# A change to a kernel

A Trainium2 kernel in Tile for eight cores. Each change is traced through the code before it is run; then its result is given, and at the end why.

## The inputs

From the reference program:

~~~python
kernel_name = 'mk_seq_postln_d1_jaxref_r8_a663a2'
~~~

The reference program's inputs, by name, type and shape, before any split over the cores:

~~~text
L0_attn_x: bfloat16 [1, 2048, 256]
L0_attn_Wq: bfloat16 [256, 256]
L0_attn_Wkv_down: bfloat16 [256, 64]
L0_attn_Wk_up: bfloat16 [64, 256]
L0_attn_Wv_up: bfloat16 [64, 256]
L0_ffn_gate_w: bfloat16 [16, 256]
L0_ffn_w1: bfloat16 [16, 176, 256]
L0_ffn_w2: bfloat16 [16, 256, 176]
L0_ffn_w3: bfloat16 [16, 176, 256]
L0_ffn_sw1: bfloat16 [352, 256]
L0_ffn_sw2: bfloat16 [256, 352]
L0_ffn_sw3: bfloat16 [352, 256]
~~~

## The kernel

This version passes the check below.

~~~python
import numpy as np
import ml_dtypes
import concourse.bass as bass
import concourse.tile as tile
from concourse import mybir
BF = mybir.dt.bfloat16
F32 = mybir.dt.float32
FR = mybir.dt.float32r
U32 = mybir.dt.uint32
ACT = mybir.ActivationFunctionType
ALU = mybir.AluOpType
ALL = [list(range(8))]
AXES = ("core_a", "core_b", "hbm")
SHIFT = 80.0
def input_shard_spec():
    return {
        "L0_attn_Wq": (None, AXES),
        "L0_attn_Wk_up": (None, AXES),
        "L0_attn_Wv_up": (None, AXES),
        "L0_ffn_w1": (AXES, None, None),
        "L0_ffn_w2": (AXES, None, None),
        "L0_ffn_w3": (AXES, None, None),
        "L0_ffn_sw1": (AXES, None),
        "L0_ffn_sw2": (None, AXES),
        "L0_ffn_sw3": (AXES, None),
    }
def _rope_table():
    freqs = 1.0 / 10000.0 ** (np.arange(0, 12, 2, dtype=np.float32) / 12)
    emb = np.arange(2048, dtype=np.float32)[:, None] * freqs[None, :].astype(np.float32)
    c, s = np.cos(emb), np.sin(emb)
    t = np.zeros((2048, 32), np.float32)
    t[:, :4] = 1.0
    t[:, 4:16:2] = c
    t[:, 5:16:2] = c
    t[:, 18:24] = -s
    t[:, 26:32] = s
    return np.ascontiguousarray(t.reshape(16, 128, 32).transpose(1, 0, 2))
L_MIN = 1e-25
L_MAX = 1e25
def _selectors():
    e = np.zeros((3, 8, 128), np.int64)
    for r in range(8):
        e[0, r], e[1, r] = r, 8 + r
        e[2, r, 0:48], e[2, r, 48:96], e[2, r, 96:128] = r, 8 + r, 16
    e = e.reshape(-1)
    return (e[None, :] == np.arange(17)[:, None]).astype(ml_dtypes.bfloat16)
def kernel(tc, ins, outs):
    nc = tc.nc
    x = ins["L0_attn_x"]
    out = outs[0].rearrange("b s d -> (b s) d")
    xf = x.rearrange("b s d -> (b s) d")
    rope_d = nc.inline_tensor(_rope_table(), name="ropetab")
    sel_d = nc.inline_tensor(_selectors(), name="seltab")
    g_dram = [nc.dram_tensor(f"g_dram{i}", [16, n], BF) for i, n in enumerate((128, 64))]
    with (
        tc.sbuf_pool(name="const", bufs=1) as cp,
        tc.sbuf_pool(name="work", bufs=2) as wp,
        tc.sbuf_pool(name="pbuf", bufs=8) as ppool,
        tc.psum_pool(name="ps_s", bufs=3) as ps_s,
        tc.psum_pool(name="ps_o", bufs=2) as ps_o,
        tc.psum_pool(name="ps_m", bufs=2) as ps_m,
        tc.psum_pool(name="ps_y", bufs=1) as ps_y,
        tc.manual_schedule(engines={mybir.EngineType.PE, mybir.EngineType.Activation, mybir.EngineType.SP, mybir.EngineType.Pool, mybir.EngineType.DVE}),
    ):
        xT = cp.tile([128, 2, 2048], BF, name="xT")
        wd = cp.tile([128, 2, 64], BF, name="wd")
        nc.sync.dma_start(out=wd[:], in_=ins["L0_attn_Wkv_down"].rearrange("(h p) l -> p h l", p=128))
        wu = cp.tile([64, 64], BF, name="wu")
        nc.scalar.dma_start(out=wu[:, 0:32], in_=ins["L0_attn_Wk_up"][:, :])
        nc.scalar.dma_start(out=wu[:, 32:64], in_=ins["L0_attn_Wv_up"][:, :])
        wall = cp.tile([128, 2, 96], BF, name="wall")
        wlo = cp.tile([128, 2, 64], BF, name="wlo")
        nc.sync.dma_start_transpose(out=xT[:, :, 0:512], in_=xf[0:512, :])
        nc.scalar.dma_start(out=wall[:, :, 0:32], in_=ins["L0_attn_Wq"].rearrange("(h p) c -> p h c", p=128))
        rope = cp.tile([128, 16, 32], F32, name="rope")
        nc.sync.dma_start(out=rope[:, 0:4, :], in_=rope_d[:, 0:4, :])
        nc.sync.dma_start_transpose(out=xT[:, :, 512:1024], in_=xf[512:1024, :])
        nc.sync.dma_start(out=rope[:, 4:16, :], in_=rope_d[:, 4:16, :])
        for j in (2, 3):
            nc.sync.dma_start_transpose(out=xT[:, :, 512 * j:512 * j + 512], in_=xf[512 * j:512 * j + 512, :])
        nat = {}
        for nm, snm in (("w1", "sw1"), ("w3", "sw3")):
            t = cp.tile([128, 3, 256], BF, name=nm + "n")
            tl = cp.tile([12, 256], BF, name=nm + "l")
            w = ins["L0_ffn_" + nm]
            sh = ins["L0_ffn_" + snm]
            nc.sync.dma_start(out=t[:, 0:2, :], in_=w[:, 0:128, :].rearrange("e p d -> p e d"))
            nc.sync.dma_start(out=t[0:48, 2, :], in_=w[0, 128:176, :])
            nc.sync.dma_start(out=t[48:96, 2, :], in_=w[1, 128:176, :])
            nc.sync.dma_start(out=t[96:128, 2, :], in_=sh[0:32, :])
            nc.sync.dma_start(out=tl[:], in_=sh[32:44, :])
            nat[nm] = (t, tl)
        w2n = cp.tile([128, 2, 396], BF, name="w2n")
        for h in range(2):
            src = ins["L0_ffn_w2"][:, 128 * h:128 * h + 128, :].rearrange("e p i -> p e i")
            nc.sync.dma_start(out=w2n[:, h, 0:256].rearrange("p (e i) -> p e i", e=2), in_=src[:, :, 0:128])
            nc.sync.dma_start(out=w2n[:, h, 256:352].rearrange("p (e i) -> p e i", e=2), in_=src[:, :, 128:176])
        nc.sync.dma_start(out=w2n[:, :, 352:396], in_=ins["L0_ffn_sw2"].rearrange("(h p) i -> p h i", p=128))
        gw = cp.tile([16, 256], BF, name="gw")
        nc.sync.dma_start(out=gw[:], in_=ins["L0_ffn_gate_w"][:, :])
        pid = nc.sync.partition_id()
        xo = [cp.tile([n, 256], BF, name=f"xo{i}") for i, n in enumerate((128, 64, 64))]
        for t, (t0, n) in zip(xo, ((0, 128), (1024, 64), (1536, 64))):
            v = xf[t0:t0 + 8 * n, :].rearrange("(r p) d -> r p d", r=8)
            nc.sync.dma_start(out=t[:], in_=v[bass.ds(pid, 1)].rearrange("o p d -> (o p) d"))
        sel = cp.tile([17, 3072], BF, name="sel")
        nc.sync.dma_start(out=sel[:], in_=sel_d[:, :])
        idb = cp.tile([128, 128], BF, name="idb")
        idf = cp.tile([128, 128], F32, name="idf")
        nc.gpsimd.memset(idb[:], 1.0)
        nc.gpsimd.affine_select(idb[:], idb[:], pattern=[[-1, 128]], compare_op=ALU.is_equal, fill=0.0, base=0, channel_multiplier=1)
        qk = cp.tile([128, 16, 4, 64], BF, name="qk")
        nc.gpsimd.memset(qk[:, :, :, 48:64], 0.0)
        nc.gpsimd.memset(qk[:, :, 0:2, 48:49], -SHIFT)
        nc.gpsimd.memset(qk[:, :, 2:4, 48:50], 1.0)
        va = cp.tile([128, 16, 98], FR, name="va")
        vz = cp.tile([128, 49], F32, name="vz")
        nc.gpsimd.memset(vz[:], 0.0)
        nc.gpsimd.memset(vz[:, 16:17], 1.0)
        for h in range(2):
            nc.gpsimd.tensor_copy(va[:, :, 49 * h + 16:49 * h + 49], vz[:, 16:49].unsqueeze(1).broadcast_to([128, 16, 33]))
        nc.gpsimd.tensor_copy(idf[:], idb[:])
        iota = cp.tile([128, 16], F32, name="iota")
        nc.gpsimd.iota(iota[:], pattern=[[1, 16]], base=0, channel_multiplier=0, allow_small_or_imprecise_dtypes=True)
        eps = cp.tile([128, 1], F32, name="eps")
        nc.gpsimd.memset(eps[:], 1e-5)
        dummy = cp.tile([128, 1], F32, name="dummy")
        mhalf = cp.tile([128, 1], F32, name="mhalf")
        nc.gpsimd.memset(mhalf[:], -0.5)
        gt = cp.tile([17, 64], BF, name="gt")
        gb = [cp.tile([128, 3, 8, n], BF, name=f"gb{i}") for i, n in enumerate((128, 64))]
        for i in range(2):
            nc.gpsimd.memset(gb[i][96:128, 2], 0.5)
        floor = cp.tile([49, 1], F32, name="floor")
        nc.gpsimd.tensor_tensor(floor[:], idf[0:49, 16:17], idf[0:49, 48:49], ALU.add)
        nc.gpsimd.tensor_scalar(floor[:], floor[:], 1e-30, None, ALU.mult)
        okc = cp.tile([128, 3], F32, name="okc")
        nc.gpsimd.memset(okc[:], 0.0)
        ones = cp.tile([128, 16], F32, name="ones")
        nc.gpsimd.memset(ones[:], 1.0)
        wz = cp.tile([128, 512], BF, name="wz")
        nc.vector.memset(wz[:], 0.0)
        def warm(count, cols=512):
            wps = ps_y.tile([128, 512], F32, name="wps", tag="y")
            for _ in range(count):
                nc.tensor.matmul(wps[:, 0:cols], wz[:, 0:128], wz[:, 0:cols], start=True, stop=True)
        def fold_weights():
            warm(5)
            pd = ps_m.tile([64, 256], BF, name="pd", tag="m")
            for h in range(2):
                nc.tensor.transpose(pd[:, 128 * h:128 * h + 128], wd[:, h, :], idb[:])
            warm(3)
            wdT = cp.tile([64, 256], BF, name="wdT")
            nc.vector.tensor_copy(wdT[:], pd[:])
            pf = ps_m.tile([128, 2, 64], F32, name="pf", tag="m")
            for h in range(2):
                nc.tensor.matmul(pf[:, h, :], wdT[:, 128 * h:128 * h + 128], wu[:], start=True, stop=True)
            warm(2)
            nc.vector.tensor_copy(wall[:, :, 32:96], pf[:])
            nc.vector.tensor_tensor(wlo[:], pf[:], wall[:, :, 32:96], ALU.subtract)
        pending = []
        def flush():
            todo = pending[:]
            pending.clear()
            for fn in todo:
                fn()
        qT = cp.tile([128, 2048], BF, name="qT")
        kT = cp.tile([128, 2048], BF, name="kT")
        def qkv(j):
            js = slice(4 * j, 4 * j + 4)
            pq = ps_m.tile([128, 4, 96], F32, name="pq", tag="m")
            for i in range(4):
                for h in range(2):
                    xt = xT[:, h, 512 * j + 128 * i:512 * j + 128 * i + 128]
                    nc.tensor.matmul(pq[:, i, :], xt, wall[:, h, :], start=h == 0, stop=False)
                    nc.tensor.matmul(pq[:, i, 32:96], xt, wlo[:, h, :], start=False, stop=h == 1)
            nc.scalar.copy(va[:, js, :].rearrange("p t (h c) -> p t h c", h=2)[:, :, :, 0:16], pq[:, :, 64:96].rearrange("p t (h c) -> p t h c", h=2))
            pending.append(lambda: rotate(j, pq))
        def rotate(j, pq):
            js = slice(4 * j, 4 * j + 4)
            src = pq[:, :, 0:64].rearrange("p t (h c) -> p t h c", h=4)
            a = wp.tile([128, 4, 4, 16], F32, name="ra")
            b = wp.tile([128, 4, 4, 16], F32, name="rb")
            tab = rope[:, js, :].unsqueeze(2)
            nc.vector.tensor_tensor(a[:], src, tab[:, :, :, 0:16].broadcast_to([128, 4, 4, 16]), ALU.mult)
            nc.vector.tensor_tensor(b[:, :, :, 0::2], src[:, :, :, 1::2], tab[:, :, :, 16:24].broadcast_to([128, 4, 4, 8]), ALU.mult)
            nc.vector.tensor_tensor(b[:, :, :, 1::2], src[:, :, :, 0::2], tab[:, :, :, 24:32].broadcast_to([128, 4, 4, 8]), ALU.mult)
            nc.vector.tensor_tensor(a[:], a[:], b[:], ALU.add)
            nc.vector.tensor_copy(qk[:, js, :, 0:16], a[:])
            nc.vector.tensor_tensor(qk[:, js, 0:2, 16:32], a[:, :, 0:2, :], qk[:, js, 0:2, 0:16], ALU.subtract)
            nc.vector.tensor_tensor(qk[:, js, 2:4, 32:48], a[:, :, 2:4, :], qk[:, js, 2:4, 0:16], ALU.subtract)
            dup = nc.scalar.copy if j == 0 else nc.vector.tensor_copy
            dup(qk[:, js, 0:2, 32:48], qk[:, js, 0:2, 0:16])
            dup(qk[:, js, 2:4, 16:32], qk[:, js, 2:4, 0:16])
        def qk_turn(j):
            pr = ps_m.tile([128, 2, 512], BF, name="pr", tag="m")
            for s in (1, 0):
                for i in range(4):
                    nc.tensor.transpose(pr[:, s, 128 * i:128 * i + 128], qk[:, 4 * j + i, 2 * s:2 * s + 2].rearrange("p h c -> p (h c)"), idb[:])
            def evac():
                nc.vector.tensor_copy(kT[:, 512 * j:512 * j + 512], pr[:, 1, :])
                (nc.scalar.copy if j == 0 else nc.vector.tensor_copy)(qT[:, 512 * j:512 * j + 512], pr[:, 0, :])
            pending.append(evac)
        o_send = [cp.tile([n, 8, 34], F32, name=f"o_send{i}") for i, n in enumerate((128, 64, 64))]
        o_recv = [cp.tile([n, 8, 34], F32, name=f"o_recv{i}") for i, n in enumerate((128, 64, 64))]
        class Block:
            def __init__(self, j):
                self.j = j
                self.groups = [[(4 * j + 1, 0, 384, 128), (4 * j + 3, 384, 128, 384)], [(4 * j + 2, 0, 256, 256)]]
                self.groups += [[(kb, 0, 512, 0)] for kb in range(4 * j, -1, -1)]
                self.count = [0, 0]
                self.total = 2 * (4 * j + 4)
                self.po = None
            def scores(self, g):
                j = self.j
                width = sum(s[2] for s in g)
                s_ps = [ps_s.tile([128, 512], F32, name="s_ps", tag="s") for _ in range(2)]
                for kb, off, w, qo in g:
                    for h in range(2):
                        nc.tensor.matmul(
                            s_ps[h][:, off:off + w],
                            kT[64 * h:64 * h + 50, 128 * kb:128 * kb + 128],
                            qT[64 * h:64 * h + 50, 512 * j + qo:512 * j + 512],
                            start=True, stop=True, tile_position=(64 * h, 0),
                        )
                ps = []
                for h in range(2):
                    p_sb = ppool.tile([128, 512], FR, name="p_sb", tag="p")
                    nc.scalar.activation(p_sb[:, 0:width], s_ps[h][:, 0:width], ACT.Exp, scale=0.25)
                    if g[0][0] >= 4 * j:
                        seg = p_sb[:].rearrange("p (s c) -> p s c", c=128)[:, 0:4:3, :] if len(g) == 2 else p_sb[:, 0:128].unsqueeze(1)
                        nc.gpsimd.affine_select(seg, seg, pattern=[[0, len(g)], [1, 128]], compare_op=ALU.is_ge, fill=0.0, base=0, channel_multiplier=-1)
                    ps.append(p_sb)
                return ps
            def values(self, g, ps):
                if self.po is None:
                    self.po = [ps_o.tile([49, 512], F32, name="po", tag="o") for _ in range(2)]
                for kb, off, w, qo in g:
                    for h in range(2):
                        for z in range(2):
                            nc.tensor.matmul(
                                self.po[z][:, qo:512],
                                va[64 * z:64 * z + 64, kb, 17 * h:17 * h + 49],
                                ps[h][64 * z:64 * z + 64, off:off + w],
                                start=self.count[z] == 0, stop=self.count[z] == self.total - 1,
                                tile_position=(64 * z, 0), skip_group_check=True,
                            )
                            self.count[z] += 1
            def evacuate(self):
                self.oa = wp.tile([49, 512], F32, name="oa")
                parts = [slice(0, 256), slice(256, 512)] if self.j == 3 else [slice(0, 512)]
                for c in parts:
                    nc.scalar.activation(self.oa[:, c], self.po[0][:, c], ACT.Identity, bias=floor[:])
                def join(c):
                    nc.vector.tensor_tensor(self.oa[:, c], self.oa[:, c], self.po[1][:, c], ALU.add)
                for c in parts:
                    pending.append(lambda c=c: join(c))
            def turn(self):
                j = self.j
                n = 128 if j < 2 else 64
                m = 512 // n
                ot = ps_m.tile([n, m, 64], F32, name="ot", tag="m")
                for i in range(m):
                    nc.tensor.transpose(ot[:, i, 0:49], self.oa[:, n * i:n * i + n], idf[0:49, 0:49])
                dst = o_send[max(j - 1, 0)][:, (4 * j if j < 2 else 0):(4 * j + 4 if j < 2 else 8), :].rearrange("p s (h c) -> p s h c", h=2)
                src = ot[:].rearrange("p s (h c) -> p s h c", h=2)[:, :, :, 0:17]
                pending.append(lambda: nc.vector.tensor_copy(dst, src))
        def exchange(i):
            with tc.collective(replica_groups=ALL, shared_outs=[o_recv[i][:]], sems=1) as cc:
                (recv,) = cc.sems
                blocks[i + 1].turn()
                flush()
                inc = cc.remote_dma_broadcast_einops(o_recv[i][:], o_send[i][:], remote_sem=recv, rearrange="R p S f -> S p R f")
                cc.wait_inc(recv, inc, acquire=[o_recv[i][:]])
        s13 = cp.tile([128, 2, 2, 396], BF, name="s13")
        s2 = cp.tile([128, 3, 256], BF, name="s2")
        s2l = cp.tile([12, 256], BF, name="s2l")
        w13 = cp.tile([128, 8, 2, 2, 396], BF, name="w13")
        w2T = cp.tile([128, 8, 3, 256], BF, name="w2T")
        w2L = cp.tile([96, 256], BF, name="w2L")
        gT = cp.tile([128, 2, 16], BF, name="gT")
        w13L = cp.tile([128, 2, 2, 8, 12], BF, name="w13L")
        def turn_w13(k):
            t, tl = nat[("w1", "w3")[k]]
            pw = ps_m.tile([128, 2, 512], BF, name="pw", tag="m")
            for h in range(2):
                for c in range(3):
                    nc.tensor.transpose(pw[:, h, 128 * c:128 * c + 128], t[:, c, 128 * h:128 * h + 128], idb[:])
                nc.tensor.transpose(pw[:, h, 384:396], tl[:, 128 * h:128 * h + 128], idb[0:12, 0:12])
            pending.append(lambda: nc.scalar.copy(s13[:, k], pw[:, :, 0:396]))
        def turn_w2():
            pw = ps_m.tile([128, 4, 256], BF, name="pw2", tag="m")
            for h in range(2):
                for c in range(3):
                    nc.tensor.transpose(pw[:, c, 128 * h:128 * h + 128], w2n[:, h, 128 * c:128 * c + 128], idb[:])
                nc.tensor.transpose(pw[0:12, 3, 128 * h:128 * h + 128], w2n[:, h, 384:396], idb[:])
            pending.append(lambda: nc.vector.tensor_copy(s2[:], pw[:, 0:3, :]))
            pending.append(lambda: nc.vector.tensor_copy(s2l[:], pw[0:12, 3, :]))
        def gather_w2():
            pg = ps_m.tile([128, 2, 16], BF, name="pg", tag="m")
            for h in range(2):
                nc.tensor.transpose(pg[:, h, :], gw[:, 128 * h:128 * h + 128], idb[0:16, 0:16])
            nc.vector.tensor_copy(gT[:], pg[:])
            with tc.collective(replica_groups=ALL, shared_outs=[w2T[:], w2L[:]], sems=1) as cc:
                (recv,) = cc.sems
                inc = cc.remote_dma_broadcast_einops(w2T[:].rearrange("p r c d -> p r (c d)"), s2[:].rearrange("p c d -> p (c d)"), remote_sem=recv, repeat="R p f -> S p R f")
                inc += cc.remote_dma_broadcast_einops(w2L[:], s2l[:], remote_sem=recv, repeat="R p f -> S (R p) f")
                cc.wait_inc(recv, inc, acquire=[w2T[:], w2L[:]])
        def gather_w13():
            with tc.collective(replica_groups=ALL, shared_outs=[w13[:]], sems=1) as cc:
                (recv,) = cc.sems
                inc = cc.remote_dma_broadcast_einops(w13[:].rearrange("p r a h c -> p r (a h c)"), s13[:].rearrange("p a h c -> p (a h c)"), remote_sem=recv, repeat="R p f -> S p R f")
                cc.wait_inc(recv, inc, acquire=[w13[:]])
        def leftover_w13():
            nc.gpsimd.tensor_copy(w13L[:], w13[:, :, :, :, 384:396].rearrange("p r k h c -> p k h r c"))
        def layernorm(dst, src, n, later=False, root=False):
            st = wp.tile([128, 6], F32, name="st")
            nc.vector.bn_stats(st[0:n], src)
            mv = wp.tile([128, 2], F32, name="mv")
            nc.vector.bn_aggr(mv[0:n], st[0:n])
            rs = wp.tile([128, 1], F32, name="rs")
            if root:
                nc.scalar.activation(rs[0:n], mv[0:n, 1:2], ACT.Sqrt, bias=eps[0:n])
                nc.vector.reciprocal(rs[0:n], rs[0:n])
            else:
                ve = wp.tile([128, 1], F32, name="ve")
                nc.vector.tensor_scalar(ve[0:n], mv[0:n, 1:2], 1e-5, None, ALU.add)
                nc.gpsimd.tensor_tensor(rs[0:n], ve[0:n], mhalf[0:n], ALU.pow)
            fin = lambda: nc.vector.tensor_scalar(dst, src, mv[0:n, 0:1], rs[0:n], ALU.subtract, ALU.mult)
            pending.append(fin) if later else fin()
        def w13c(k, c, h):
            return w13[:, c % 8, k, h, 128 * (c // 8):128 * (c // 8) + 128] if c < 24 else w13L[:, k, h].rearrange("p r c -> p (r c)")
        class Piece:
            def __init__(self, i):
                self.i, self.n = i, (128, 64, 64)[i]
                n = self.n
                self.base = (0, 1024, 1536)[i]
                self.x1 = cp.tile([n, 256], F32, name=f"x1_{i}")
                self.xh = cp.tile([128, 2, n], BF, name=f"xh_{i}")
                self.hT = cp.tile([128, 25, n], BF, name=f"hT_{i}")
                self.fs = cp.tile([n, 256], BF, name=f"fs_{i}")
                self.fr = cp.tile([n, 8, 256], BF, name=f"fr_{i}")
                self.xl = cp.tile([128, 2, n], BF, name=f"xl_{i}")
                self.y = None
            def norm(self):
                n, i = self.n, self.i
                o = o_recv[i][:].rearrange("p r (h c) -> p r h c", h=2)
                xr = wp.tile([n, 256], F32, name=f"xr{i}", bufs=1)
                rl = wp.tile([n, 8, 2, 1], F32, name=f"rl{i}", bufs=1)
                nc.vector.reciprocal(rl[:], o[:, :, :, 16:17])
                nc.vector.tensor_tensor(xr[:].rearrange("p (r h c) -> p r h c", r=8, h=2), o[:, :, :, 0:16], rl[:].broadcast_to([n, 8, 2, 16]), ALU.mult)
                nc.vector.tensor_tensor(xr[:], xr[:], xo[i][:], ALU.add)
                layernorm(self.x1[:], xr[:], n, True)
            def count(self):
                n, i = self.n, self.i
                l = o_recv[i][:].rearrange("p r (h c) -> p (r h) c", h=2)[:, :, 16]
                ge = wp.tile([n, 16], F32, name="ge", bufs=1)
                nc.vector.tensor_scalar(ge[:], l, L_MIN, None, ALU.is_ge)
                nc.vector.scalar_tensor_tensor(ge[:], l, L_MAX, ge[:], ALU.is_le, ALU.mult, accum_out=okc[0:n, i:i + 1])
            def turn(self):
                n = self.n
                px = ps_m.tile([128, 2, 128], F32, name="px", tag="m")
                for h in range(2):
                    nc.tensor.transpose(px[:, h, 0:n], self.x1[:, 128 * h:128 * h + 128], idf[0:n, 0:n])
                def evac():
                    nc.vector.tensor_copy(self.xh[:], px[:, :, 0:n])
                    nc.vector.tensor_tensor(self.xl[:], px[:, :, 0:n], self.xh[:], ALU.subtract)
                pending.append(evac)
            def gate(self):
                n, i = self.n, self.i
                pl = ps_m.tile([n, 16], F32, name="pl", tag="m")
                k = 0
                for t in (self.xh, self.xl):
                    for h in range(2):
                        nc.tensor.matmul(pl[:], t[:, h, :], gT[:, h, :], start=k == 0, stop=k == 3)
                        k += 1
                pending.extend(self.pick(pl))
            def pick(self, pl):
                n, i = self.n, self.i
                m8 = wp.tile([n, 8], F32, name=f"m8{i}", bufs=1)
                self.nm = wp.tile([n, 1], F32, name=f"nm{i}", bufs=1)
                self.eg = wp.tile([n, 16], F32, name=f"eg{i}", bufs=1)
                self.se = wp.tile([n, 1], F32, name=f"se{i}", bufs=1)
                self.mk = wp.tile([n, 16], F32, name=f"mk{i}", bufs=1)
                i8 = wp.tile([n, 8], U32, name=f"i8{i}", bufs=1)
                fi = wp.tile([n, 2], F32, name=f"fi{i}", bufs=1)
                lg = wp.tile([n, 16], F32, name=f"lg{i}", bufs=1)
                self.lg = lg
                mk = self.mk
                return [
                    lambda: nc.vector.tensor_copy(lg[:], pl[:]),
                    lambda: nc.vector.max(m8[:], lg[:]),
                    lambda: nc.vector.tensor_scalar(self.nm[:], m8[:, 0:1], -1.0, None, ALU.mult),
                    lambda: nc.vector.max_index(i8[:], m8[:], lg[:]),
                    lambda: nc.vector.tensor_copy(fi[:], i8[:, 0:2]),
                    lambda: nc.vector.tensor_scalar(mk[:], iota[0:n], fi[:, 0:1], None, ALU.is_equal),
                    lambda: nc.vector.scalar_tensor_tensor(mk[:], iota[0:n], fi[:, 1:2], mk[:], ALU.is_equal, ALU.add),
                ]
            def gate_exp(self):
                nc.scalar.activation(self.eg[:], self.lg[:], ACT.Exp, bias=self.nm[:], accum_out=self.se[:])
            def gates(self):
                n, i = self.n, self.i
                re = wp.tile([n, 1], F32, name=f"re{i}", bufs=1)
                nc.vector.reciprocal(re[:], self.se[:])
                nc.vector.tensor_scalar(self.mk[:], self.mk[:], re[:], 0.5, ALU.mult, ALU.mult)
                self.g = wp.tile([n, 17], BF, name=f"g{i}", bufs=1)
                nc.vector.memset(self.g[:, 16:17], 0.5)
                nc.vector.tensor_tensor(self.g[:, 0:16].rearrange("p (w r) -> p r w", w=2), self.eg[:].rearrange("p (r w) -> p r w", w=2), self.mk[:].rearrange("p (r w) -> p r w", w=2), ALU.mult)
            def gate_turn(self):
                n, i = self.n, self.i
                pgt = ps_m.tile([17, n], BF, name="pgt", tag="m")
                nc.tensor.transpose(pgt[:], self.g[:], idb[0:n, 0:n])
                pending.append(lambda: nc.vector.tensor_copy(gt[:], pgt[:]) if i == 2 else self.spread(pgt))
            def spread(self, pgt):
                n, i = self.n, self.i
                gs = wp.tile([16, n], BF, name=f"gs{i}", bufs=1)
                nc.vector.tensor_copy(gs[:], pgt[0:16, :])
                nc.sync.dma_start(out=g_dram[i][:, :], in_=gs[:])
                gd = g_dram[i][:, :].rearrange("(w r) t -> w r t", w=2)
                nc.sync.dma_start(out=gb[i][:, 0:2], in_=gd.unsqueeze(0).broadcast_to([128, 2, 8, n]))
                for w in range(2):
                    nc.sync.dma_start(out=gb[i][48 * w:48 * w + 48, 2], in_=gd[w].unsqueeze(0).broadcast_to([48, 8, n]))
            def spread_pe(self, z):
                n = self.n
                pg = ps_s.tile([128, 8, n], F32, name="pgb", tag="s")
                for c in range(8):
                    nc.tensor.matmul(pg[:, c, :], sel[:, 128 * (8 * z + c):128 * (8 * z + c) + 128], gt[:], start=True, stop=True)
                hT = self.hT[:, 8 * z:8 * z + 8, :]
                gs = wp.tile([128, 8, n], BF, name="gsp", bufs=2)
                nc.scalar.copy(gs[:], pg[:])
                pending.append(lambda: nc.vector.tensor_tensor(hT, hT, gs[:], ALU.mult))
            def up(self, cs, tail, u3_m=False, copy=False, tanh=False):
                n, i = self.n, self.i
                per = (512 if tail else 256) // n
                m = 96 if cs[0] == 24 else 128
                nn = len(cs)
                tanh = tanh or not tail
                if tail:
                    u1 = ps_s.tile([128, per, n], F32, name="u1", tag="s")[0:m, 0:nn]
                    u3 = ps_m.tile([128, per, n], F32, name="u3", tag="m") if u3_m else ps_o.tile([128, per, n], F32, name="u3", tag="o")
                    u3 = u3[0:m, 0:nn]
                else:
                    u = ps_m.tile([128, 2, per, n], F32, name="u", tag="m")
                    u1, u3 = u[0:m, 0, 0:nn], u[0:m, 1, 0:nn]
                for k, u in ((0, u1), (1, u3)):
                    for c in cs:
                        for h in range(2):
                            nc.tensor.matmul(u[:, c - cs[0], :], w13c(k, c, h), self.xh[:, h, :], start=h == 0, stop=h == 1)
                hT = self.hT[0:m, cs[0]:cs[0] + nn, :]
                th = wp.tile([128, per, n], BF, name=f"th{tail}{i}", bufs=3 if tail else 2)[0:m, 0:nn]
                nc.scalar.activation(th, u1, ACT.Tanh if tanh else ACT.Silu, scale=0.5 if tanh else 1.0)
                gain = 2.0 if m == 128 and not tanh else 0.5 if m == 96 and tanh else 1.0
                if copy:
                    t3 = wp.tile([128, per, n], BF, name=f"t3{i}", bufs=2)[0:m, 0:nn]
                    nc.scalar.activation(t3, u3, ACT.Copy, scale=gain)
                    u3, gain = t3, 1.0
                def combine():
                    uu = th
                    if tanh:
                        uu = wp.tile([128, per, n], BF, name=f"uu{tail}{i}", bufs=2)[0:m, 0:nn]
                        nc.vector.scalar_tensor_tensor(uu, th, 1.0, u1, ALU.add, ALU.mult)
                    if gain == 1.0:
                        nc.vector.tensor_tensor(hT, uu, u3, ALU.mult)
                    else:
                        nc.vector.scalar_tensor_tensor(hT, u3, gain, uu, ALU.mult, ALU.mult)
                pending.append(combine)
            def weigh(self, cs, pool=False):
                z, lo, hi = cs[0] // 8, cs[0] % 8, cs[-1] % 8 + 1
                hT = self.hT[:, cs[0]:cs[-1] + 1, :]
                (nc.gpsimd if pool else nc.vector).tensor_tensor(hT, hT, gb[self.i][:, z, lo:hi], ALU.mult)
            def down(self, cs, pool=None, tag="y"):
                n, i = self.n, self.i
                if self.y is None:
                    self.left = 29
                    shape = [128, 256] if n == 128 else [128, 2, n]
                    self.y = (pool or ps_y).tile(shape, F32, name="y", tag=tag)
                def go(a, b, col, width):
                    start, stop = self.left == 29, self.left == 1
                    if n == 128:
                        nc.tensor.matmul(self.y[:, col:col + width], a, b, start=start, stop=stop, skip_group_check=True)
                    else:
                        for h in range(col // 128, (col + width) // 128):
                            nc.tensor.matmul(self.y[:, h, :], b[:, 128 * h - col:128 * h - col + 128], a, start=start and h == 0, stop=stop and h == 1, skip_group_check=True)
                    self.left -= 1
                for c in cs:
                    hT = self.hT[:, c, :] if c < 24 else self.hT[0:96, c, :]
                    go(hT, w2T[:, c % 8, c // 8, :] if c < 24 else w2L[:], 0, 256)
                    if c == 0:
                        for t in (self.xh, self.xl):
                            for h in range(2):
                                go(t[:, h, :], idb[:], 128 * h, 128)
            def flip(self):
                ys = wp.tile(list(self.y.shape), F32, name=f"ys{self.i}", bufs=1)
                nc.scalar.copy(ys[:], self.y[:])
                self.y = ys
                if self.n == 64:
                    self.y = ps_m.tile([64, 256], F32, name="yt", tag="m")
                    return lambda y=self.y: [nc.tensor.transpose(y[:, 128 * h:128 * h + 128], ys[:, h, :], idf[:]) for h in range(2)]
            def close(self, root=False):
                layernorm(self.fs[:], self.y[:], self.n, root=root)
            def publish(self, close=None):
                n = self.n
                with tc.collective(replica_groups=ALL, shared_outs=[self.fr[:]], sems=1) as cc:
                    (recv,) = cc.sems
                    (close or self.close)()
                    inc = cc.remote_dma_broadcast_einops(self.fr[:], self.fs[:], remote_sem=recv, repeat="R p f -> S p R f")
                    cc.wait_inc(recv, inc, acquire=[self.fr[:]])
                nc.sync.dma_start(out=out[self.base:self.base + 8 * n, :].rearrange("(r p) d -> p r d", r=8), in_=self.fr[:])
        cnt_s = cp.tile([16, 3], F32, name="cnt_s")
        cnt_r = cp.tile([16, 8, 3], F32, name="cnt_r")
        flag_f = cp.tile([16, 1], F32, name="flag_f")
        flag = cp.tile([16, 1], mybir.dt.int32, name="flag")
        def tally():
            pc = ps_m.tile([16, 3], F32, name="pc", tag="m")
            nc.tensor.matmul(pc[:], ones[:], okc[:], start=True, stop=True)
            pending.append(lambda: nc.vector.tensor_copy(cnt_s[:], pc[:]))
        def share_tally():
            with tc.collective(replica_groups=ALL, shared_outs=[cnt_r[:]], sems=1) as cc:
                (recv,) = cc.sems
                inc = cc.remote_dma_broadcast_einops(cnt_r[:], cnt_s[:], remote_sem=recv, repeat="R p f -> S p R f")
                cc.wait_inc(recv, inc, acquire=[cnt_r[:]])
        def judge():
            nc.vector.tensor_reduce(flag_f[:], cnt_r[:].rearrange("p r f -> p (r f)"), mybir.AxisListType.X, ALU.add)
            nc.vector.tensor_scalar(flag[:], flag_f[:], 32767.5, None, ALU.is_lt)
        def true_max(j):
            for t in range(4 * j, 4 * j + 4):
                for h in range(2):
                    top = wp.tile([128, 4], F32, name="top")
                    keys = 128 * (t + 1)
                    nch = (keys + 511) // 512
                    for z in range(nch):
                        w = min(512, keys - 512 * z)
                        sp = ps_s.tile([128, 512], F32, name="sp", tag="s")
                        nc.tensor.matmul(
                            sp[:, 0:w], qT[64 * h:64 * h + 48, 128 * t:128 * t + 128], kT[64 * h:64 * h + 48, 512 * z:512 * z + w],
                            start=True, stop=True, tile_position=(64 * h, 0),
                        )
                        ss = ppool.tile([128, 512], F32, name="ss", tag="p")
                        nc.vector.tensor_copy(ss[:, 0:w], sp[:, 0:w])
                        if z == nch - 1:
                            seg = ss[:, w - 128:w]
                            nc.gpsimd.affine_select(seg, seg, pattern=[[-1, 128]], compare_op=ALU.is_ge, fill=-3.0e38, base=0, channel_multiplier=1)
                        nc.vector.tensor_reduce(top[:, z:z + 1], ss[:, 0:w], mybir.AxisListType.X, ALU.max)
                    m = wp.tile([128, 1], F32, name="m")
                    nc.vector.tensor_reduce(m[:], top[:, 0:nch], mybir.AxisListType.X, ALU.max)
                    nc.vector.tensor_scalar(m[:], m[:], -1.0, None, ALU.mult)
                    nc.vector.tensor_copy(qk[:, t, h, 48:49], m[:])
                    nc.vector.tensor_tensor(qk[:, t, h, 49:50], m[:], qk[:, t, h, 48:49], ALU.subtract)
        def start_again():
            for j in range(4):
                true_max(j)
                qk_turn(j)
                flush()
            for j in range(4):
                blocks[j] = bl = Block(j)
                for g in bl.groups:
                    bl.values(g, bl.scores(g))
                bl.evacuate()
                flush()
                if j == 0:
                    bl.turn()
                    flush()
                else:
                    exchange(j - 1)
            for p in P:
                p.y = None
                p.norm()
                flush()
                p.turn()
                flush()
                p.gate()
                flush()
                p.gate_exp()
                p.gates()
                p.gate_turn()
                flush()
                per = 512 // p.n
                for c in list(range(0, 24, per)) + [24]:
                    p.up(list(range(c, c + per)) if c < 24 else [24], True)
                    flush()
                for z in range(3):
                    if p.i < 2:
                        p.weigh(list(range(8 * z, 8 * z + 8)))
                    else:
                        p.spread_pe(z)
                    flush()
                    p.down(list(range(8 * z, 8 * z + 8)))
                p.down([24])
                turn = p.flip()
                if turn:
                    turn()
                p.publish()
                flush()
        P = [Piece(i) for i in range(3)]
        blocks = [Block(j) for j in range(4)]
        steps = [(bl, g) for bl in blocks for g in bl.groups]
        last = {}
        for n, (bl, g) in enumerate(steps):
            last[bl.j] = n
        def eighth(c):
            return list(range(8 * c, 8 * c + 8))
        first, second = {}, {}
        def a(step, fn, *args):
            first.setdefault(step, []).append((fn, args))
        def b(step, fn, *args):
            second.setdefault(step, []).append((fn, args))
        e1, e2 = last[1] + 1, last[2] + 1
        a(1, qk_turn, 1)
        a(1, qkv, 2)
        a(2, turn_w13, 0)
        a(3, qkv, 3)
        b(3, turn_w13, 1)
        a(4, gather_w13)
        a(4, blocks[0].turn)
        a(5, qk_turn, 2)
        a(7, qk_turn, 3)
        a(e1, turn_w2)
        a(e1, warm, 2)
        a(e1 + 1, exchange, 0)
        a(e1 + 2, gather_w2)
        a(e1 + 5, P[0].norm)
        a(e1 + 8, P[0].turn)
        a(e1 + 9, P[0].gate)
        a(e2, P[0].up, [0, 1], False)
        b(e2, P[0].up, [2, 3], False)
        a(e2 + 1, exchange, 1)
        a(e2 + 2, P[0].gate_exp)
        a(e2 + 3, P[0].gates)
        a(e2 + 3, leftover_w13)
        a(e2 + 4, P[0].gate_turn)
        a(e2 + 4, P[0].up, [4, 5], False)
        a(e2 + 5, P[1].norm)
        a(e2 + 6, P[0].up, [6, 7], False)
        a(e2 + 8, P[1].turn)
        a(e2 + 9, P[1].gate)
        a(e2 + 10, P[0].weigh, eighth(0))
        a(e2 + 10, P[0].up, [8, 9], False)
        a(e2 + 11, P[1].gate_exp)
        a(e2 + 12, P[1].gates)
        a(e2 + 12, P[0].count)
        a(e2 + 12, P[1].count)
        a(e2 + 12, P[0].up, [10, 11], False)
        a(e2 + 13, P[1].gate_turn)
        a(e2 + 14, P[0].down, eighth(0))
        a(e2 + 14, P[0].weigh, [8, 9, 10, 11])
        def do(fn, *a):
            flush()
            fn(*a)
        fold_weights()
        do(qkv, 0)
        do(qkv, 1)
        rot1 = pending.pop()
        warm(12, 256)
        do(qk_turn, 0)
        warm(8, 256)
        flush()
        pending.append(rot1)
        LOOK = 3
        ready = {}
        for n in range(LOOK):
            ready[n] = steps[n][0].scores(steps[n][1])
        for n, (bl, g) in enumerate(steps):
            flush()
            for fn, args in first.get(n, []):
                do(fn, *args)
            while len(ready) + n < len(steps) and len(ready) <= (2 if steps[n + len(ready)][0].j == 1 else LOOK):
                m = n + len(ready)
                ready[m] = steps[m][0].scores(steps[m][1])
            flush()
            for fn, args in second.get(n, []):
                do(fn, *args)
            bl.values(g, ready.pop(n))
            if n == last[bl.j]:
                if bl.j == 3:
                    nc.scalar.activation(dummy[:], mhalf[:], ACT.Silu)
                bl.evacuate()
        flush()
        o, q, p = P
        def take(fn, *a, **k):
            at = len(pending)
            fn(*a, **k)
            new = pending[at:]
            del pending[at:]
            return new
        def run(*lists):
            lists = [list(x) for x in lists]
            while any(lists):
                for x in lists:
                    if x:
                        x.pop(0)()
        o12 = take(o.up, [12, 13, 14, 15], True, u3_m=True)
        exchange(2)
        run(o12)
        o16 = take(o.up, [16, 17, 18, 19], True)
        o20 = take(o.up, [20, 21, 22, 23], True)
        run(o16)
        o.weigh([16, 17, 18, 19], True)
        o.weigh([12, 13, 14, 15])
        q0 = take(q.up, eighth(0), True, copy=True)
        o24 = take(o.up, [24], True, u3_m=True)
        run(o20)
        o.weigh([20, 21, 22, 23], True)
        q8 = take(q.up, eighth(1), True, copy=True)
        q16 = take(q.up, eighth(2), True, copy=True)
        q24 = take(q.up, [24], True, u3_m=True, copy=True)
        nc.scalar.activation(dummy[:], mhalf[:], ACT.Exp)
        fin = take(p.norm)
        o.down([8, 9, 10, 11])
        run(q0, o24)
        run(fin)
        xh = take(p.turn)
        run(q8)
        o.down([12, 13, 14, 15, 16])
        run(xh)
        q.weigh(eighth(0), True)
        q.weigh(eighth(1), True)
        pk = take(p.gate)
        run(q16)
        q.weigh(eighth(2), True)
        run(pk)
        p.gate_exp()
        p0 = take(p.up, eighth(0), True)
        p8 = take(p.up, eighth(1), True)
        o.down([17, 18, 19])
        p.gates()
        run(q24, [p.count])
        gt_ = take(p.gate_turn)
        tl = take(tally)
        o.down([20, 21])
        run(gt_, tl)
        s0 = take(p.spread_pe, 0)
        s8 = take(p.spread_pe, 1)
        o.down([22, 23, 24])
        o.flip()
        run(p0)
        q.down(eighth(0), ps_o, "o")
        q.down(eighth(1))
        q.down(eighth(2))
        q.down([24])
        yt = q.flip()
        run(p8, s0, s8)
        share_tally()
        p16 = take(p.up, eighth(2), True)
        p24 = take(p.up, [24], True)
        yt()
        s16 = take(p.spread_pe, 2)
        nc.scalar.activation(dummy[:], eps[:], ACT.Sqrt)
        o.publish()
        run(p16, p24, s16)
        q.publish()
        judge()
        p.down([24])
        for z in range(3):
            p.down(eighth(z))
        p.flip()()
        p.publish(lambda: p.close(True))
        bad = nc.values_load(flag[0:1, 0:1], skip_runtime_bounds_check_because="only compared with zero")
        with tc.If(bad > 0):
            start_again()
~~~

## The check

Each version is built for the chip and then run in the instruction-level simulator with its race detector on. The run must end, and the outputs must be finite and agree with the reference within bounds. A version can fail by a data race, a semaphore race, a deadlock, NaN or inf, wrong values, a read of memory that it has not written, or a refusal by the build. The simulator fills memory that was never written with NaN and refuses most reads of bytes that still belong to an earlier tile. Tile gives a tile its slot at its first write; tiles of one tag take their slots in the order in which the code first writes them, while other ready work may be reordered; a deadlock over slots is found when the kernel is built. The race detector takes semaphore waits and drains, with what follows from them, as order. Queue order serves between TensorE's matmuls and transposes, except in the row-tile case below; on another engine it does not order a compute instruction's write after an earlier compute instruction's read, whatever the distance. It also counts as data races, when nothing orders them, two engines on one PSUM bank and 32-partition quadrant, reads included; two matmuls from different row tiles of one tiling mode into one bank and quadrant; and two Pool instructions in which different Q7 cores both read or both write the same 16 partitions, the cores being counted from each operand's start partition. A wait on an engine's compute instruction covers its earlier compute instructions. Most reads of SBUF or PSUM bytes last written under another tensor's name are refused, padding included.

## Change 1, to the kernel above

~~~diff
--- before.py
+++ after.py
@@ -149,7 +149,7 @@
             pd = ps_m.tile([64, 256], BF, name="pd", tag="m")
             for h in range(2):
                 nc.tensor.transpose(pd[:, 128 * h:128 * h + 128], wd[:, h, :], idb[:])
-            warm(3)
+            warm(5, 128)
             wdT = cp.tile([64, 256], BF, name="wdT")
             nc.vector.tensor_copy(wdT[:], pd[:])
             pf = ps_m.tile([128, 2, 64], F32, name="pf", tag="m")
@@ -174,8 +174,13 @@
                     xt = xT[:, h, 512 * j + 128 * i:512 * j + 128 * i + 128]
                     nc.tensor.matmul(pq[:, i, :], xt, wall[:, h, :], start=h == 0, stop=False)
                     nc.tensor.matmul(pq[:, i, 32:96], xt, wlo[:, h, :], start=False, stop=h == 1)
-            nc.scalar.copy(va[:, js, :].rearrange("p t (h c) -> p t h c", h=2)[:, :, :, 0:16], pq[:, :, 64:96].rearrange("p t (h c) -> p t h c", h=2))
-            pending.append(lambda: rotate(j, pq))
+            v = lambda: nc.scalar.copy(va[:, js, :].rearrange("p t (h c) -> p t h c", h=2)[:, :, :, 0:16], pq[:, :, 64:96].rearrange("p t (h c) -> p t h c", h=2))
+            if j == 0:
+                rotate(j, pq)
+                v()
+            else:
+                v()
+                pending.append(lambda: rotate(j, pq))
         def rotate(j, pq):
             js = slice(4 * j, 4 * j + 4)
             src = pq[:, :, 0:64].rearrange("p t (h c) -> p t h c", h=4)
@@ -187,20 +192,29 @@
             nc.vector.tensor_tensor(b[:, :, :, 1::2], src[:, :, :, 0::2], tab[:, :, :, 24:32].broadcast_to([128, 4, 4, 8]), ALU.mult)
             nc.vector.tensor_tensor(a[:], a[:], b[:], ALU.add)
             nc.vector.tensor_copy(qk[:, js, :, 0:16], a[:])
+            nc.vector.tensor_tensor(qk[:, js, 2:4, 32:48], a[:, :, 2:4, :], qk[:, js, 2:4, 0:16], ALU.subtract)
             nc.vector.tensor_tensor(qk[:, js, 0:2, 16:32], a[:, :, 0:2, :], qk[:, js, 0:2, 0:16], ALU.subtract)
-            nc.vector.tensor_tensor(qk[:, js, 2:4, 32:48], a[:, :, 2:4, :], qk[:, js, 2:4, 0:16], ALU.subtract)
             dup = nc.scalar.copy if j == 0 else nc.vector.tensor_copy
-            dup(qk[:, js, 0:2, 32:48], qk[:, js, 0:2, 0:16])
-            dup(qk[:, js, 2:4, 16:32], qk[:, js, 2:4, 0:16])
+            src = a if j == 0 else qk[:, js, :, 0:16]
+            dup(qk[:, js, 2:4, 16:32], src[:, :, 2:4])
+            dup(qk[:, js, 0:2, 32:48], src[:, :, 0:2])
         def qk_turn(j):
-            pr = ps_m.tile([128, 2, 512], BF, name="pr", tag="m")
+            if j == 0:
+                pr = [ps_o.tile([128, 512], BF, name="pr", tag="o")[:] for _ in range(2)]
+            else:
+                pr = ps_m.tile([128, 2, 512], BF, name="pr", tag="m")
+                pr = [pr[:, 0], pr[:, 1]]
+            def k():
+                nc.vector.tensor_copy(kT[:, 512 * j:512 * j + 512], pr[1])
+            def q():
+                (nc.scalar.copy if j < 2 else nc.vector.tensor_copy)(qT[:, 512 * j:512 * j + 512], pr[0])
             for s in (1, 0):
                 for i in range(4):
-                    nc.tensor.transpose(pr[:, s, 128 * i:128 * i + 128], qk[:, 4 * j + i, 2 * s:2 * s + 2].rearrange("p h c -> p (h c)"), idb[:])
-            def evac():
-                nc.vector.tensor_copy(kT[:, 512 * j:512 * j + 512], pr[:, 1, :])
-                (nc.scalar.copy if j == 0 else nc.vector.tensor_copy)(qT[:, 512 * j:512 * j + 512], pr[:, 0, :])
-            pending.append(evac)
+                    nc.tensor.transpose(pr[s][:, 128 * i:128 * i + 128], qk[:, 4 * j + i, 2 * s:2 * s + 2].rearrange("p h c -> p (h c)"), idb[:])
+                if j == 0:
+                    (q, k)[s]()
+            if j:
+                pending.extend([k, q])
         o_send = [cp.tile([n, 8, 34], F32, name=f"o_send{i}") for i, n in enumerate((128, 64, 64))]
         o_recv = [cp.tile([n, 8, 34], F32, name=f"o_recv{i}") for i, n in enumerate((128, 64, 64))]
         class Block:
@@ -606,7 +620,6 @@
             second.setdefault(step, []).append((fn, args))
         e1, e2 = last[1] + 1, last[2] + 1
         a(1, qk_turn, 1)
-        a(1, qkv, 2)
         a(2, turn_w13, 0)
         a(3, qkv, 3)
         b(3, turn_w13, 1)
@@ -615,7 +628,6 @@
         a(5, qk_turn, 2)
         a(7, qk_turn, 3)
         a(e1, turn_w2)
-        a(e1, warm, 2)
         a(e1 + 1, exchange, 0)
         a(e1 + 2, gather_w2)
         a(e1 + 5, P[0].norm)
@@ -659,6 +671,9 @@
         ready = {}
         for n in range(LOOK):
             ready[n] = steps[n][0].scores(steps[n][1])
+            if n == 0:
+                flush()
+                qkv(2)
         for n, (bl, g) in enumerate(steps):
             flush()
             for fn, args in first.get(n, []):
~~~

### Trace

1. The hunks, in order.
 - `warm(5, 128)`: PE writes to the `wps` tile (ps_y, tag y), columns 0:128.
 - `qkv`: for j=0, `rotate` is emitted at once and the ACT copy `v` into `va` follows; other j keep the old order.
 - `rotate`: the low-part subtracts swap order, and for j=0 the ACT duplicates read `a` (F32) in place of `qk[..., 0:16]`.
 - `qk_turn`: j=0 uses two [128,512] BF tiles in ps_o, tag o, with immediate evacuations; other j use ps_m and queue `[k, q]` in `pending`.
 - `a(1, qkv, 2)` is removed.
 - `a(e1, warm, 2)` is removed.
 - The LOOK loop gains `flush()` and `qkv(2)` after `scores` of step 0.

2. Warm hunks. `wps` is never read and every matmul there has start=True, so width and count touch no value. The next user of tag y after the start is `P[0].down`, which waits for the slot's release. Closed.

3. Could `v` after `rotate(0)` collide on the bank of `pq`? DVE reads `pq[:, :, 0:64]` and ACT reads `pq[:, :, 64:96]` in the same bank. Both belong to one tile, and the framework orders any two engines on one bank within a tile, reads included. ACT first issues the two `dup` copies, which wait on DVE's `a`, and then `v`. DVE waits for none of these within `rotate(0)`, so there is no cycle. `va[:, 0:4, ...]` is written before `values` of step 0 is emitted. Closed.

4. `src = a if j == 0`: `a[:, :, 2:4]` is [128,4,2,16] and the output `qk[:, 0:4, 2:4, 16:32]` is [128,4,2,16]. An F32-to-BF copy on ACT, SBUF to SBUF, is legal. The value is bf16 of `a`, the same quantity DVE puts in columns 0:16. The layout stays q = (hi, lo, hi) and k = (hi, hi, lo). The earlier `src` (the PSUM view) was used before the rebinding. Tag `ra` has two slots; `rotate(2)` reuses that of j=0 and waits on ACT's copies, which depend on nothing later. Closed.

5. `qk_turn(0)`: s=1 comes first, so `pr[1]` takes one o slot, and `(q, k)[1]` is `k`, which copies `pr[1]` to `kT[:, 0:512]`. Then s=0 fills `pr[0]`, and `q` copies it to `qT` on ACT. Heads 2:4 of `qk` are keys, which matches. The banks differ, so PE's second set does not meet DVE's read. Each tile is 1 KiB in a 2 KiB slot that `po` already sizes.

6. Does `po` inherit bad written-bits from these transposes? The first `po[z]` matmul has `start=self.count[z] == 0`; by the Trainium skill's PSUM page it clears the bits of the whole bank over the quadrants written. Columns 0:128, first reached by kb=0 without start, are then overwritten. The two `po` tiles wait for the two evacuations, already issued. Closed.

7. ps_m slots, alternating: `pd` 0, `pf` 1, `pq0` 0, `pq1` 1, `pq2` 0, `pr` of j=1 1, `pw` 0, `pq3` 1. At `qkv(2)` the readers of `pq0` are all emitted. The new `flush()` runs `rot1`, so `pq1`'s readers are emitted before the j=1 `pr`. `rotate(2, pq2)` runs at the flush opening n=0, before `pw`. No slot cycle.

8. The removed `a(1, qkv, 2)` also took its `do` call, whose first act is `flush()`. Which flush now runs the j=1 evacuations? Block 0 has 2 + 1 = 3 steps (n = 0, 1, 2), so step 3 is block 1's first group.
 - After the LOOK loop `ready` = {0, 1, 2}.
 - n=0: `len(ready)` is 3 and `steps[3]` has j = 1, so the limit is 2 and 3 <= 2 fails. `values` pops 0, leaving {1, 2}.
 - n=1: the opening `flush()` runs with nothing of j=1's turn queued. `do(qk_turn, 1)` flushes, emits eight transposes, and then `pending.extend([k, q])`. `first[1]` holds no further entry.
 - The `while` follows directly: `len(ready)` is 2, `steps[1 + 2]` has j = 1, and 2 <= 2 holds. So `steps[3][0].scores(...)` is emitted now.
 - Only after the loop does `flush()` emit `k` and `q` for j=1.

9. What does that `scores` call read? The group is `[(5, 0, 384, 128), (7, 384, 128, 384)]` with j=1. The operands are `kT[64*h:64*h+50, 640:768]` and `qT[..., 640:1024]`, then `kT[..., 896:1024]` and `qT[..., 896:1024]`. The only writers of columns 512:1024 before this in program order would be `k()` and `q()` of `qk_turn(1)`. `qk_turn(0)` wrote 0:512 only, and neither tensor has a memset. In the old list, `do(qkv, 2)` flushed those copies before the `while`.

10. Could the framework order the copies first anyway? Dependencies come from the traced access order: a read traced before a write makes the write wait for the read. PE is also under manual schedule. Nothing can turn the pair round, so on every schedule the score matmuls read SBUF columns of `kT` and `qT` that have never been written.

11. Other blocks. At n=5, `qk_turn(2)` is the only entry, but block 2's scores come later, since block 1 spans steps 3 to 9; a flush follows in the same trip. `qk_turn(3)` at n=7 has the same slack. In `start_again` a `flush()` follows each `qk_turn(j)`. Only j=1 is hit.

12. Forecast. The unwritten read at step 3's scores is certain and comes early. Those bytes hold the NaN fill, which would go on through the exponentials, but the unwritten read is the first fault met. No race or build fault appeared before it.

Verdict before the run: it reads memory that it has not written, or goes out of bounds (chance of passing: 4 in 100).

### Result

The version read memory that it had not written, or went out of bounds.

~~~text
concourse.bass_interp.WorkerFailure: Worker process crashed during simulation: 1 (exit code 1), 2 (exit code 1), 3 (exit code 1), 4 (exit code 1), 5 (exit code 1), 6 (exit code 1), 7 (exit code 1), 8 (exit code 1)
Worker 1 raised RuntimeError: Attempt to read data for sbuf tensor kT_202 (id: 39) accessed memory that's uninitialized
(The other workers' errors are in this exception's `raised`, and on stderr.)
~~~

## Trying a fix

Steps 8 to 10 found it. `kT_202` in the message is the tile `kT`; worker 1's refused read fits the scores of step 3, which need columns 640:768 and 896:1024 before the queued `k` and `q` of `qk_turn(1)` are emitted. A flush has to follow that turn.

~~~diff
--- before.py
+++ after.py
@@ -621,4 +621,5 @@
         e1, e2 = last[1] + 1, last[2] + 1
         a(1, qk_turn, 1)
+        a(1, flush)
         a(2, turn_w13, 0)
         a(3, qkv, 3)
~~~

At n=1 the entry `flush` now emits both evacuations before the `while` traces the scores of step 3, so columns 512:1024 are written first. They wait on transposes already issued, and no tile is added. Block 2's scores first come at n=7, after `qk_turn(2)` was flushed. The remaining risk is a fault hidden behind this one, in the new `ps_o` tiles or the earlier `qkv(2)`; their slot order recounts cleanly. Chance of passing: 91 in 100.

The patched version passed the check.

The run confirms that emitting the queued `k` and `q` before the `while` of n=1 is enough, and that the check finds no second fault behind it; the patched version was not run on a chip. The patch cures the fault and gives up no part of the change: the order it restores is the one this read needs. By the code, a plain `flush()` just before the `while` would also put these writes before the read, but it would run in every trip; that form was not run.

## Why change 1 failed

The deciding rule is Tile's: the order in which accesses are traced sets which bytes a read gets, and in straight code Tile by itself makes no read wait for a write traced after it. Before the change, the `flush()` inside `do` for the next entry, `qkv`, protected these lines. A chip would be harmed too (not run): the matmuls would take whatever SBUF held, so the scores of block 1's first group could be wrong.

The trace in hindsight. The forecast was right, and by the real cause. Steps 8 to 10 decided it, and they hold. Step 7's flushes hold: `rot1` is the only entry at the new `flush()`, and `rotate(2, pq2)` runs at the flush opening n=0. Step 11's count holds: block 1 has 2 + 5 = 7 groups, steps 3 to 9.

The result settles that the build was not refused, and the run of the patched version that the change held no other fault that the check finds. The message names only `kT`; that the copy into `qT` came late as well is read from the code.

To carry over. When a scheduled call is removed from a list whose dispatcher flushes queued work first, check which later flush now emits the queued writes, and whether a read of those bytes is emitted before it.
